# A change to a kernel

A Trainium2 kernel in raw Bass. Each change is traced through the code before it is run; then its result is given, and at the end why.

## The inputs

From the reference program:

~~~python
kernel_name = 'mk_decoder_postln_d2_seqx_r4_08af53'
~~~

The reference program's inputs, by name, type and shape:

~~~text
x: float32 [4, 1024, 256]
ctx_1024: float32 [4, 77, 256]
L0_attn_Wq: float32 [256, 256]
L0_attn_Wk: float32 [256, 256]
L0_attn_Wv: float32 [256, 256]
L0_attn_Wf: float32 [256, 16]
L0_attn_Wbet: float32 [256, 16]
L0_attn_Wo: float32 [256, 256]
L0_attn_delta: float32 [16]
L0_attn_lamb_params: float32 [256]
L0_attn_norm_weight: float32 [256]
L0_attn_gate_w1: float32 [256, 16]
L0_attn_gate_w2: float32 [16, 256]
L0_ffn_w_gate: float32 [1024, 256]
L0_ffn_w_up: float32 [1024, 256]
L0_ffn_w_down: float32 [256, 1024]
L1_attn_Wq: float32 [256, 256]
L1_attn_Wk: float32 [256, 256]
L1_attn_Wv: float32 [256, 256]
L1_attn_Wo: float32 [256, 256]
L1_attn_bo: float32 [256]
L1_attn_wk_comp: float32 [16]
L1_attn_wv_comp: float32 [16]
L1_attn_pe: float32 [16, 256]
L1_attn_Wg: float32 [256, 3]
L1_attn_bg: float32 [3]
L1_xattn_Wq: float32 [256, 256]
L1_xattn_Wk: float32 [256, 256]
L1_xattn_Wv: float32 [256, 256]
L1_xattn_gru_wih: float32 [768, 256]
L1_xattn_gru_whh: float32 [768, 256]
L1_xattn_gru_bih: float32 [768]
L1_xattn_gru_bhh: float32 [768]
L1_xattn_slot_norm_w: float32 [256]
L1_xattn_input_norm_w: float32 [256]
L1_ffn_w1_w: float32 [1024, 256]
L1_ffn_w1_s: float32 [1024]
L1_ffn_w2_w: float32 [1024, 256]
L1_ffn_w2_s: float32 [1024]
L1_ffn_h1_w: float32 [1024, 1024]
L1_ffn_h1_s: float32 [1024]
L1_ffn_h2_w: float32 [1024, 1024]
L1_ffn_h2_s: float32 [1024]
L1_ffn_w3_w: float32 [256, 1024]
L1_ffn_w3_s: float32 [256]
~~~

## The kernel

This version passes the check below. Parts that the changes do not touch are left out, as marked.

~~~python
from contextlib import ExitStack
import concourse.bass as bass
import numpy as np
from concourse import mybir
F32 = mybir.dt.float32
BF16 = mybir.dt.bfloat16
ALU = mybir.AluOpType
ACT = mybir.ActivationFunctionType
AX = mybir.AxisListType
P = 128
B, S, D = 4, 1024, 256
C = D // P
T = B * S
W = 512
NT = T // W
M = 77
INNER = 1024
CI = INNER // P
H, DH = 16, 16
EPS_LN = 1e-5
ONE = 1
STAGES = (1, 2, 3, 4, 5, 6)
class Stage:
    def __init__(self, nc, name):
        self.nc, self.name, self.memory, self.counters = nc, name, ExitStack(), []
    def sb(self, name, shape, dt=F32):
        return self.memory.enter_context(self.nc.sbuf_tensor(f"{self.name}_{name}", shape, dt))
    def ps(self, name, shape=(P, W), dt=F32):
        return self.memory.enter_context(self.nc.psum_tensor(f"{self.name}_{name}", list(shape), dt))
    def sem(self, name):
        self.counters.append(self.memory.enter_context(self.nc.semaphore(f"{self.name}_{name}")))
        return self.counters[-1]
    def shared_out(self, act):
        share = -(-len(self.counters) // 4)
        with self.nc.Block() as block:
            for k, engine in enumerate((block.vector, block.scalar, block.gpsimd, block.sync)):
                @engine
                def _(eng, mine=self.counters[k * share:(k + 1) * share]):
                    for sem in mine:
                        act(eng, sem)
    def start_counters(self):
        self.shared_out(lambda eng, sem: eng.sem_inc(sem, ONE))
    def close(self):
        self.shared_out(lambda eng, sem: eng.sem_clear(sem))
        self.memory.close()
def load_stream(nc, xf, x_in):
    st = Stage(nc, "load")
    x_here = st.sem("x_here")
    with nc.Block() as block:
        @block.sync
        def _(sp):
            for b in range(B):
                sp.dma_start(xf[:, :, b * S:(b + 1) * S], x_in[:, :, b * S:(b + 1) * S]).then_inc(x_here, 16)
            sp.wait_ge(x_here, 16 * B)
    st.close()
def store_stream(nc, xf, x_out):
    st = Stage(nc, "store")
    x_out_done = st.sem("x_out_done")
    with nc.Block() as block:
        @block.sync
        def _(sp):
            for b in range(B):
                sp.dma_start(x_out[:, :, b * S:(b + 1) * S], xf[:, :, b * S:(b + 1) * S]).then_inc(x_out_done, 16)
            sp.wait_ge(x_out_done, 16 * B)
# ... lines 65 to 133 stand in the diff
    ctx_sb = st.sb("ctx", [M, B, D])
    ctxT_sb = st.sb("ctxT", [P, C, B * M])
    gel = st.sb("gelu", [M, 2, W])
    g = st.sb("g", [M, 2, W])
    ps_h = [st.ps(f"h{k}") for k in range(2)]
    ps_o = [[st.ps(f"o{k}{c}") for c in range(C)] for k in range(2)]
    ctx_here, h_done, gelu_done, g_done = (st.sem(n) for n in ("ctx_here", "h_done", "gelu_done", "g_done"))
    o_done, add_done = st.sem("o_done"), st.sem("add_done")
    cols = [slice(t * W, (t + 1) * W) for t in range(NT)]
    with nc.Block() as block:
# ... lines 144 to 148 left out
        def _(pe):
            pe.wait_ge(ctx_here, 32)
            def out(t):
                b = t * W // S
# ... lines 153 to 158 left out
            for t in range(NT):
                b = t * W // S
                if t >= 2:
                    pe.wait_ge(g_done, t - 1)
                for c in range(C):
                    mm = pe.matmul(ps_h[t % 2][0:M, :], ctxT_sb[:, c, b * M:(b + 1) * M], xf[:, c, cols[t]],
# ... lines 165 to 168 left out
            out(NT - 1)
        @block.scalar
        def _(act):
            for t in range(NT):
# ... lines 173 to 177 left out
        def _(dve):
            def add(t):
                for c in range(C):
                    dve.wait_ge(o_done, C * t + c + 1)
                    dve.tensor_tensor(xf[:, c, cols[t]], ps_o[t % 2][c][:], xf[:, c, cols[t]], ALU.add).then_inc(add_done, 1)
            for t in range(NT):
# ... lines 184 to 191 left out
def ternary_ffn(nc, xf, w1T, w2T, h1T, h2T, w3T, scales):
    st = Stage(nc, "ffn1")
# ... lines 194 to 203 left out
    ps = [st.ps(f"bank{k}") for k in range(8)]
    w_here = [st.sem(f"w_here{k}") for k in range(5)]
    x_ready, x_added = st.sem("x_ready"), st.sem("x_added")
    gate_done, up_done, silu_done, gated = (st.sem(n) for n in ("gate_done", "up_done", "silu_done", "gated"))
    mix1_done, gelu1_done, mix2_done, gelu2_done, out_done = (
        st.sem(n) for n in ("mix1_done", "gelu1_done", "mix2_done", "gelu2_done", "out_done"))
    st.start_counters()
    with nc.Block() as block:
# ... lines 212 to 220 left out
        def _(pe):
# ... lines 222 to 224 left out
            with pe.Fori(0, NT) as t:
                pe.wait_ge(x_ready, ONE + t + 1)
                for m in range(CI):
                    rows = slice(m * P, (m + 1) * P)
# ... lines 229 to 251 left out
                pe.wait_ge(x_added, ONE + t * C)
# ... lines 253 to 258 left out
        def _(act):
            act.wait_ge(w_here[1], ONE + 16)
            with act.Fori(0, NT) as t:
                for m in range(CI):
                    act.wait_ge(gate_done, ONE + t * CI + m + 1)
                    act.wait_ge(gated, ONE + t * CI + max(m - 1, 0))
                    act.activation(silu[:, m % 2, :], ps[m % 2][:], ACT.Silu, scale=sc[:, m:m + 1]).then_inc(silu_done, 1)
                for m in range(CI):
                    act.wait_ge(mix1_done, ONE + t * CI + m + 1)
                    act.activation(hb[:, m, :], ps[4 + m % 2][:], ACT.Gelu,
                                   scale=sc[:, 2 * CI + m:2 * CI + m + 1]).then_inc(gelu1_done, 1)
                act.wait_ge(mix1_done, ONE + t * CI + CI)
                for m in range(CI):
                    act.wait_ge(mix2_done, ONE + t * CI + m + 1)
                    act.activation(ha[:, m, :], ps[4 + m % 2][:], ACT.Gelu,
                                   scale=sc[:, 3 * CI + m:3 * CI + m + 1]).then_inc(gelu2_done, 1)
        @block.vector
        def _(dve):
            dve.wait_ge(w_here[1], ONE + 16)
            with dve.Fori(0, NT) as t:
                dve.wait_ge(up_done, ONE + t * CI)
                dve.wait_ge(x_added, ONE + t * C)
                dve.tensor_copy(xt[:], xf[:, :, bass.ts(t, W)]).then_inc(x_ready, 1)
                dve.wait_ge(out_done, ONE + t * C)
                for m in range(CI):
                    dve.wait_ge(silu_done, ONE + t * CI + m + 1)
                    dve.wait_ge(up_done, ONE + t * CI + m + 1)
                    dve.scalar_tensor_tensor(out=ha[:, m, :], in0=ps[2 + m % 2][:], scalar=sc[:, CI + m:CI + m + 1],
                                             in1=silu[:, m % 2, :], op0=ALU.mult, op1=ALU.mult).then_inc(gated, 1)
                for c in range(C):
                    dve.wait_ge(out_done, ONE + t * C + c + 1)
                    dve.scalar_tensor_tensor(out=xf[:, c, bass.ts(t, W)], in0=ps[6 + c][:],
                                             scalar=sc[:, 4 * CI + c:4 * CI + c + 1], in1=xt[:, c, :],
                                             op0=ALU.mult, op1=ALU.add).then_inc(x_added, 1)
    st.close()
def slot_attention(nc, xf, io, mean_w, eps):
    G3 = 3 * D
    ROUNDS = 3
    TW = S // W
    RMS_EPS = eps[:, 1:2]
    st = Stage(nc, "slot")
    ctxT = st.sb("ctxT", [P, C, B * M])
    wkT, wq, wvT = st.sb("wkT", [P, C, D]), st.sb("wq", [P, C, D]), st.sb("wvT", [P, C, D])
    wihT, whhT = st.sb("wihT", [P, C, G3]), st.sb("whhT", [P, C, G3])
    vecs = st.sb("vectors", [P, 2 * C + 12])
    bias = st.sb("bias", [P, 8])
    sq = st.sb("ctx_square", [P, C, B * M])
    rinv = st.sb("ctx_inverse", [P, B * M])
    root = st.sb("ctx_root", [P, B * M])
    pn = st.sb("ctx_normed", [P, C, B * M])
    kT, vT = st.sb("kT", [P, C, B * M]), st.sb("vT", [P, C, B * M])
# ... lines 310 to 323 stand in the diff
    hid, new = st.sb("hidden", [P, 2, W]), st.sb("new", [P, 2, W])
    pre, arg = st.sb("reset_hidden", [P, 2, W]), st.sb("new_argument", [P, 2, W])
    dif, dif2 = st.sb("difference", [P, 2, W]), st.sb("gated_difference", [P, 2, W])
# ... lines 327 to 337 stand in the diff
        def _(sp):
            for dst, src in ((ctxT, "ctxT"), (wkT, "slot_wkT"), (wq, "slot_wq"), (wvT, "slot_wvT"), (wihT, "slot_wihT"),
                             (whhT, "slot_whhT"), (vecs, "slot_vectors")):
                sp.dma_start(dst[:], io[src]).then_inc(here, 16)
        @block.tensor
        def _(pe):
            pe.wait_ge(s["csq_done"], ONE + 1)
            for c in range(C):
                mm = pe.matmul(bank[0][:, 0:B * M], mean_w[:], sq[:, c, :], start=c == 0, stop=c == C - 1)
            mm.then_inc(s["cms_done"], 1)
            pe.wait_ge(s["pn_done"], ONE + C)
            for k, w in enumerate((wkT, wvT)):
                for m in range(C):
                    for c in range(C):
                        mm = pe.matmul(bank[1 + 2 * k + m][:, 0:B * M], w[:, c, m * P:(m + 1) * P], pn[:, c, :],
# ... lines 353 to 355 left out
            for m in range(C):
                for c in range(C):
                    mm = pe.matmul(bank[5 + m][:, 0:B * M], wq[:, c, m * P:(m + 1) * P], kT[:, c, :],
                                   start=c == 0, stop=c == C - 1)
                mm.then_inc(s["keys_done"], 1)
            for b in range(B):
                for h in range(2):
                    n = 2 * b + h
                    if n >= 2:
                        pe.wait_ge(s["vals_copied"], ONE + n - 1)
                    for c in range(C):
                        mm = pe.matmul(bank[1 + n % 2][0:M, 0:G3 // 2], vT[:, c, b * M:(b + 1) * M],
# ... lines 368 to 413 stand in the diff
            act.activation(sq[:], ctxT[:], ACT.Square).then_inc(s["csq_done"], 1)
            act.wait_ge(s["cms_done"], ONE + 1)
            act.activation(root[:], bank[0][:, 0:B * M], ACT.Sqrt, bias=RMS_EPS).then_inc(s["croot_done"], 1)
            for k, dst in enumerate((kT, vT)):
                for m in range(C):
                    act.wait_ge(s["kv_done"], ONE + 2 * k + m + 1)
                    act.copy(dst[:, m, :], bank[1 + 2 * k + m][:, 0:B * M]).then_inc(s["kv_copied"], 1)
            for b in range(B):
                for h in range(2):
                    n = 2 * b + h
                    act.wait_ge(s["vals_done"], ONE + n + 1)
# ... lines 425 to 483 stand in the diff
            dve.memset(ones_m[:], 1.0).then_inc(s["ones_set"], 1)
            dve.tensor_tensor(bias[:, 0:4], vecs[:, 4:8], vecs[:, 10:14], ALU.add).then_inc(s["bias_ready"], 1)
            dve.wait_ge(s["bias_ready"], ONE + 1)
            dve.tensor_scalar(bias[:, 0:4], bias[:, 0:4], 0.5, None, ALU.mult).then_inc(s["bias_ready"], 1)
            dve.tensor_copy(bias[:, 4:6], vecs[:, 8:10]).then_inc(s["bias_ready"], 1)
            dve.tensor_scalar(bias[:, 6:8], vecs[:, 14:16], 0.5, None, ALU.mult).then_inc(s["bias_ready"], 1)
            dve.wait_ge(s["croot_done"], ONE + 1)
            dve.reciprocal(rinv[:], root[:]).then_inc(s["cinv_done"], 1)
            dve.wait_ge(s["cinv_done"], ONE + 1)
            for c in range(C):
                dve.scalar_tensor_tensor(out=pn[:, c, :], in0=ctxT[:, c, :], scalar=vecs[:, C + c:C + c + 1],
                                         in1=rinv[:], op0=ALU.mult, op1=ALU.mult).then_inc(s["pn_done"], 1)
            for m in range(C):
                dve.wait_ge(s["keys_done"], ONE + m + 1)
# ... lines 498 to 556 stand in the diff
    TT = 128
    N = T // TT
    HALF = INNER // 2
    MAGIC = 1.5 * 2.0 ** 23
    st = Stage(nc, "ffn0")
    wf = [st.sb(f"w_float{k}", [P, 2 * INNER]) for k in range(3)]
    wq = [st.sb(f"w_tern{k}", [P, 2 * INNER], BF16) for k in range(3)]
# ... lines 564 to 579 left out
    ps_x = st.ps("xT", [P, D])
    ps_q = st.ps("xqT_bank", [P, C, TT], BF16)
    ps_g = [st.ps(f"gate{k}") for k in range(2)]
    ps_u = [st.ps(f"up{k}") for k in range(2)]
    ps_h = st.ps("hqT_bank", [P, CI, TT], BF16)
    ps_o = st.ps("out", [P, 2, D])
    names = ("here consts wsum_done wtot_done wm_done wstep wq_done x_copied x_turned xmax xstep xr_done xq_done xq_turned "
             "xqT_done gu_done silu_done h_done hmax hstep hr_done hq_done h_turned hqT_done down_done o_done o_turned "
             "added h_half").split()
    s = {n: st.sem(n) for n in names}
    def cols(n):
        return bass.ts(n, TT)
    st.start_counters()
    with nc.Block() as block:
        @block.sync
        def _(sp):
            for k, name in enumerate(("q_gateT", "q_upT", "q_downT")):
# ... lines 597 to 599 left out
        def _(pe):
# ... lines 601 to 605 left out
            def turn_x(n, u):
                pe.wait_ge(s["x_copied"], ONE + n + 1)
# ... lines 608 to 669 left out
        def _(act):
# ... lines 671 to 676 left out
            def copy_x(n, u):
                act.wait_ge(s["x_turned"], ONE + n)
                act.copy(xc[:, u, :, :], xf[:, :, cols(n)]).then_inc(s["x_copied"], 1)
            def round_x(n, u):
                act.wait_ge(s["xstep"], ONE + 5 * n + 5)
                act.wait_ge(s["xq_done"], ONE + n)
                act.activation(xr[:], ps_x[:], ACT.Identity, bias=magic[:], scale=xm[:, u, 3:4]).then_inc(s["xr_done"], 1)
# ... lines 684 to 692 left out
            def round_h(n, u):
                act.wait_ge(s["hstep"], ONE + 4 * n + 4)
                act.wait_ge(s["hq_done"], ONE + n)
                act.activation(hr[:], h[:], ACT.Identity, bias=magic[:], scale=hm[:, u, 3:4]).then_inc(s["hr_done"], 1)
# ... lines 697 to 700 left out
            def scale_o(n, u):
                act.wait_ge(s["down_done"], ONE + n + 1)
                act.wait_ge(s["o_turned"], ONE + n)
                act.activation(o[:], ps_o[:, 0, :], ACT.Copy, scale=hm[:, u, 4:5]).then_inc(s["o_done"], 1)
# ... lines 705 to 740 left out
        def _(dve):
# ... lines 742 to 744 left out
            dve.reciprocal(wscale[:], wmean[:]).then_inc(s["wstep"], 1)
# ... lines 746 to 824 left out
def sparse_attention(nc, xf, io, eps):
    QT, NQ, PAD = 128, S // 128, 64
    NB, SEL = S // 16, 16
    CS, WK = NB + SEL, PAD + QT
    WIN, KEYS = NB + WK, CS + WK
    G = 4
    UQ = 4
    NG = H // G
# ... lines 833 to 835 left out
    st = Stage(nc, "nsa")
# ... lines 837 to 882 left out
    prob = st.sb("prob", [P, 2, G * KEYS])
    pT, pTs = st.sb("probT", [P, 2, 2, G * QT]), st.sb("prob_selT", [G * SEL, 2, QT])
    outs = st.sb("outs", [P, 2, NG, OW])
    den, rden, rg = (st.sb(n, [P, NG * 3 * G]) for n in ("sum", "sum_inverse", "branch_weight"))
    wo3 = st.sb("weighted", [P, NG, 3 * G, DH])
    two = st.sb("comp_and_window", [P, NG, G, DH])
    att = st.sb("attention", [P, D])
# ... lines 890 to 902 left out
    s = {n: st.sem(n) for n in names}
# ... lines 904 to 906 left out
    LATE = ONE + 1
    AHEAD = ONE + NG
    with nc.Block() as block:
# ... lines 910 to 917 left out
        def _(pe_):
# ... lines 919 to 922 left out
            with pe_.Fori(0, B) as b:
                pe_.wait_ge(s["x_copied"], ONE + b + 1)
# ... lines 925 to 983 left out
                pe_.sem_inc(s["carrier"], 1)
                with pe_.Fori(0, NQ // UQ) as i:
                    n0 = b * NQ + i * UQ
                    k0 = n0 * NG
                    def scores(k):
                        t, g, u = k // NG, k % NG, k // NG % 2
                        if g == 0:
                            pe_.wait_ge(s["tile_copied"], ONE + (n0 + t) * 5 + 5)
# ... lines 992 to 994 left out
                        for j in range(G):
                            c, _, par = head(g, j)
                            rows = slice(32 * j, 32 * j + 32)
                            mm = pe_.matmul(S_[:, j, 0:KEYS], q_t[rows, u, c, :], k_t[rows, u, 2 * c + par, :], start=False, stop=True)
                        mm.then_inc(s["scores_done"], 1)
                    def turn(k):
# ... lines 1001 to 1007 left out
                        pe_.transpose(T_[0:G * SEL, 2, 0:QT], prob[:, u, G * WIN:], ident[:]).then_inc(s["turned"], 1)
# ... lines 1009 to 1020 left out
                    def turn_out(t, k):
                        pe_.wait_ge(s["att_done"], ONE + n0 + t + 1)
# ... lines 1023 to 1026 left out
                    def through_wo(t):
                        pe_.wait_ge(s["attT_moved"], ONE + n0 + t + 1)
# ... lines 1029 to 1049 left out
        def _(act):
            act.wait_ge(s["here"], ONE + 16 * len(loads))
            act.wait_ge(s["consts"], ONE + 9)
            with act.Fori(0, B) as b:
                act.wait_ge(s["x_added"], ONE + b * C * NQ)
                act.copy(xb[:, :, PAD:], xf[:, :, bass.ts(b, S)]).then_inc(s["x_copied"], 1)
                for r in range(4):
# ... lines 1057 to 1059 left out
                    for par in range(2):
                        act.activation(keo[:, m, par, PAD + t * W:PAD + (t + 1) * W], kr[:, m, x], ACT.Copy,
                                       scale=parity[:, par:par + 1]).then_inc(s["k_split"], 1)
# ... lines 1063 to 1085 left out
                act.sem_inc(s["carrier"], 1)
                with act.Fori(0, NQ // UQ) as i:
                    n0 = b * NQ + i * UQ
# ... lines 1089 to 1139 left out
                pool.sem_inc(s["carrier"], 1)
# ... lines 1141 to 1145 left out
                        pool.sem_inc(s["carrier"], 1)
# ... lines 1147 to 1151 left out
                        pool.sem_inc(s["carrier"], 1)
                        pool.tensor_copy(vcp_t[P - PAD:P, u, :, VA:], vprev[P - PAD:P, bass.ds(t, 1), :, :].rearrange("p o h d -> p (o h) d")).then_inc(s["tile_copied"], 1)
                        pool.wait_ge(s["tile_copied"], ONE + 5 * n + 5)
                        pool.sem_inc(s["carrier"], 1)
        @block.vector
        def _(dve):
# ... lines 1158 to 1174 left out
            with dve.Fori(0, B) as b:
# ... lines 1176 to 1206 left out
                dve.sem_inc(s["carrier"], 1)
                dve.max(top[:], imp[:]).then_inc(s["top_done"], 1)
                dve.wait_ge(s["top_done"], ONE + b + 1)
                dve.sem_inc(s["carrier"], 1)
# ... lines 1211 to 1236 left out
                dve.sem_inc(s["carrier"], 1)
                with dve.Fori(0, NQ // UQ) as i:
                    n0 = b * NQ + i * UQ
# ... lines 1240 to 1292 left out
def mesa_attention(nc, xf, io, eps):
# ... lines 1294 to 1300 left out
    st = Stage(nc, "mesa")
# ... lines 1302 to 1309 left out
    upto, after = st.sb("upto", [P, L]), st.sb("after", [P, L])
# ... lines 1311 to 1343 left out
    mult = st.sb("multipliers", [P, 2, DH, SYS])
# ... lines 1345 to 1376 left out
    def schedule(eng, core, ends):
        def group(g, ahead, u):
            n = None if g is None else g * SEG
            p = None if ahead is None else ahead * SEG
            plus = lambda m, k: None if m is None else m + k
            core(n, None, p, u, 0, None, g, None)
            ends(n, p, u, 0, n)
            core(plus(n, 1), p, plus(p, 1), u, 1, 0, g, g)
            ends(plus(n, 1), plus(p, 1), u, 1, plus(n, 1))
            core(None, plus(p, 1), None, u, None, 1, g, None)
        group(None, 0, 0)
        group(None, 1, 1)
        eng.sem_inc(s["carrier"], 1)
        with eng.Fori(0, NGRP // 2 - 1) as i:
            for u in range(2):
                group(2 * i + u, 2 * i + 2 + u, u)
        group(NGRP - 2, None, 0)
        group(NGRP - 1, None, 1)
    st.start_counters()
    with nc.Block() as block:
# ... lines 1397 to 1403 left out
                sp.sem_inc(s["carrier"], 1)
                sp.wait_ge(s["eft_done"], ONE + n + 1)
                sp.sem_inc(s["carrier"], 1)
                sp.wait_ge(s["d_mm"], ONE + 4 * n + 4)
                sp.sem_inc(s["carrier"], 1)
                sp.dma_start(ef_row, eFT[:, u, q, :]).then_inc(s["ef_row_here"], 16)
                sp.wait_ge(s["a_mm"], ONE + 8 * n + 8)
                sp.sem_inc(s["carrier"], 1)
# ... lines 1412 to 1562 left out
        def _(act):
# ... lines 1564 to 1649 left out
            def turn_solution(n):
# ... lines 1651 to 1653 left out
                for e in range(2):
                    act.activation(kbT[:, :, e, :], bk[6][:, 0:D].rearrange("p (c t) -> p c t", c=C), ACT.Copy,
                                   scale=parity[:, e:e + 1]).then_inc(s["kbt_done"], 1)
# ... lines 1657 to 1729 left out
        def _(pool):
# ... lines 1731 to 1753 left out
                pool.sem_inc(s["carrier"], 1)
# ... lines 1755 to 1765 left out
            def keys(n, u, q, before):
# ... lines 1767 to 1814 left out
                pool.sem_inc(s["carrier"], 1)
                x = xf[:, :, bass.ts(n, L)]
                pool.tensor_tensor(x, wo6[:], x, ALU.add).then_inc(s["x_added"], 1)
# ... lines 1818 to 1836 left out
        def _(dve):
# ... lines 1838 to 1842 left out
            def solve(g, u, base):
# ... lines 1844 to 1856 left out
                def row(k):
# ... lines 1858 to 1910 left out
                for k in range(DH - 2, -1, -1):
# ... lines 1912 to 1923 left out
                    if k:
                        upto_step(known)
                        part = step(dve.tensor_tensor(Yu[:, k - 1, :], Yu[:, k - 1, :], red[:], ALU.subtract))
# ... lines 1927 to 1934 left out
def decoder(nc, io, x_out):
    whole = Stage(nc, "all")
    xf = whole.sb("x", [P, C, T])
    mean_w = whole.sb("mean_w", [P, P])
    eps = whole.sb("eps", [P, 4])
# ... lines 1940 to 2053 left out
~~~

## The check

Each version is built for the chip and then run in the instruction-level simulator with its race detector on. The run must end, and the outputs must be finite and agree with the reference within bounds. A version can fail by a data race, a semaphore race, a deadlock, NaN or inf, wrong values, a read of memory that it has not written, or a refusal by the build. The simulator fills memory that was never written with NaN and refuses most reads of bytes that still belong to an earlier tile.

## Change 1, to the kernel above

~~~diff
--- before.py
+++ after.py
@@ -65,69 +65,62 @@
     st.close()
 def layer_norm(nc, name, xf, mean_w, eps_ln):
     st = Stage(nc, name)
-    cen = st.sb("centred", [P, 2, C, W])
     sq = st.sb("square", [P, 2, C, W])
-    sd = st.sb("deviation", [P, 2, W])
+    ln = st.sb("var_log", [P, NT, W])
     rs = st.sb("inverse", [P, 2, W])
-    ps_mean = [st.ps(f"mean{k}") for k in range(2)]
-    ps_var = [st.ps(f"var{k}") for k in range(2)]
+    ps_mean = [st.ps(f"mean{k}") for k in range(3)]
+    ps_var = [st.ps(f"var{k}") for k in range(3)]
     mean_done, cen_done, sq_done, var_done = (st.sem(n) for n in ("mean_done", "cen_done", "sq_done", "var_done"))
-    sd_done, rs_done, norm_done = (st.sem(n) for n in ("sd_done", "rs_done", "norm_done"))
+    ln_done, rs_done, norm_done = (st.sem(n) for n in ("ln_done", "rs_done", "norm_done"))
     cols = [slice(t * W, (t + 1) * W) for t in range(NT)]
     with nc.Block() as block:
         @block.tensor
         def _(pe):
             def var(t):
                 pe.wait_ge(sq_done, t + 1)
-                if t >= 2:
-                    pe.wait_ge(sd_done, t - 1)
-                for c in range(C):
-                    mm = pe.matmul(ps_var[t % 2][:], mean_w[:], sq[:, t % 2, c, :], start=c == 0, stop=c == C - 1)
+                if t >= 3:
+                    pe.wait_ge(ln_done, t - 2)
+                for c in range(C):
+                    mm = pe.matmul(ps_var[t % 3][:], mean_w[:], sq[:, t % 2, c, :], start=c == 0, stop=c == C - 1)
                 mm.then_inc(var_done, 1)
             for t in range(NT):
+                if t >= 3:
+                    pe.wait_ge(cen_done, t - 2)
+                for c in range(C):
+                    mm = pe.matmul(ps_mean[t % 3][:], mean_w[:], xf[:, c, cols[t]], start=c == 0, stop=c == C - 1)
+                mm.then_inc(mean_done, 1)
                 if t >= 2:
-                    pe.wait_ge(cen_done, t - 1)
-                for c in range(C):
-                    mm = pe.matmul(ps_mean[t % 2][:], mean_w[:], xf[:, c, cols[t]], start=c == 0, stop=c == C - 1)
-                mm.then_inc(mean_done, 1)
-                if t >= 1:
-                    var(t - 1)
+                    var(t - 2)
+            var(NT - 2)
             var(NT - 1)
         @block.vector
         def _(dve):
-            def scale(t):
-                dve.wait_ge(sd_done, t + 1)
-                if t >= 2:
-                    dve.wait_ge(norm_done, t - 1)
-                dve.reciprocal(rs[:, t % 2, :], sd[:, t % 2, :]).then_inc(rs_done, 1)
-                dve.wait_ge(rs_done, t + 1)
-                dve.tensor_tensor(xf[:, :, cols[t]], cen[:, t % 2, :, :],
-                                  rs[:, t % 2, :].unsqueeze(1).to_broadcast([P, C, W]), ALU.mult).then_inc(norm_done, 1)
             for t in range(NT):
                 dve.wait_ge(mean_done, t + 1)
-                if t >= 2:
-                    dve.wait_ge(norm_done, t - 1)
-                    dve.wait_ge(sq_done, t - 1)
-                dve.tensor_tensor(cen[:, t % 2, :, :], xf[:, :, cols[t]],
-                                  ps_mean[t % 2][:].unsqueeze(1).to_broadcast([P, C, W]), ALU.subtract).then_inc(cen_done, 1)
-                if t >= 1:
-                    scale(t - 1)
-            scale(NT - 1)
+                dve.tensor_tensor(xf[:, :, cols[t]], xf[:, :, cols[t]],
+                                  ps_mean[t % 3][:].unsqueeze(1).to_broadcast([P, C, W]), ALU.subtract).then_inc(cen_done, 1)
+            for t in range(NT):
+                dve.wait_ge(rs_done, t + 1)
+                dve.wait_ge(cen_done, t + 1)
+                dve.tensor_tensor(xf[:, :, cols[t]], xf[:, :, cols[t]],
+                                  rs[:, t % 2, :].unsqueeze(1).to_broadcast([P, C, W]), ALU.mult).then_inc(norm_done, 1)
         @block.scalar
         def _(act):
-            def root(t):
-                act.wait_ge(var_done, t + 1)
-                if t >= 2:
-                    act.wait_ge(rs_done, t - 1)
-                act.activation(sd[:, t % 2, :], ps_var[t % 2][:], ACT.Sqrt, bias=eps_ln[:, 0:1]).then_inc(sd_done, 1)
             for t in range(NT):
                 act.wait_ge(cen_done, t + 1)
                 if t >= 2:
                     act.wait_ge(var_done, t - 1)
-                act.activation(sq[:, t % 2, :, :], cen[:, t % 2, :, :], ACT.Square).then_inc(sq_done, 1)
-                if t >= 1:
-                    root(t - 1)
-            root(NT - 1)
+                act.activation(sq[:, t % 2, :, :], xf[:, :, cols[t]], ACT.Square).then_inc(sq_done, 1)
+                if t >= 2:
+                    act.activation(ln[:, t - 2, :], ps_var[(t - 2) % 3][:], ACT.Ln, bias=eps_ln[:, 0:1]).then_inc(ln_done, 1)
+            for t in (NT - 2, NT - 1):
+                act.wait_ge(var_done, t + 1)
+                act.activation(ln[:, t, :], ps_var[t % 3][:], ACT.Ln, bias=eps_ln[:, 0:1]).then_inc(ln_done, 1)
+            for t in range(NT):
+                act.wait_ge(ln_done, t + 1)
+                if t >= 2:
+                    act.wait_ge(norm_done, t - 1)
+                act.activation(rs[:, t % 2, :], ln[:, t, :], ACT.Exp, scale=-0.5).then_inc(rs_done, 1)
     st.close()
 def context_mixture(nc, xf, ctx, ctxT):
     st = Stage(nc, "mix")
@@ -310,14 +303,13 @@
     keys = st.sb("keys", [P, C, B * M])
     vals = st.sb("values", [M, B, G3])
     key_b, val_b = st.sb("key_b", [P, C, M]), st.sb("val_b", [M, G3])
-    slots = [st.sb(f"slots{k}", [P, C, S]) for k in range(2)]
+    slots = [st.sb(f"slots{k}", [P, C, T]) for k in range(2)]
     ssq = st.sb("slot_square", [P, C, S])
-    sroot = st.sb("slot_root", [M, S])
     srs = st.sb("slot_inverse", [M, S])
     score = st.sb("score", [M, S])
     prob = st.sb("prob", [M, S])
     attn = st.sb("attn", [M, S])
-    den = st.sb("mass", [M, S])
+    minv = st.sb("mass_inverse", [M, S])
     mx, nmx, zsum, zinv = (st.sb(n, [M, 1]) for n in ("top", "minus_top", "sum", "sum_inverse"))
     ones_m = st.sb("ones", [M, M])
     gate_r, gate_z = st.sb("reset", [P, 2, W]), st.sb("update", [P, 2, W])
@@ -327,11 +319,34 @@
     bank = [st.ps(f"bank{k}") for k in range(8)]
     here = st.sem("inputs_here")
     names = ("bias_ready csq_done cms_done croot_done cinv_done pn_half pn_done kv_done kv_copied keys_done keys_copied "
-             "vals_done vals_copied ones_set row_ready slots_square ms_done sroot_done srs_done scores_done scaled top_done "
-             "minus_done prob_done zinv_done attn_done mass_done mass_moved attn_normed hid_done reset_done update_done "
-             "cell_done pre_done arg_done new_done dif_done dif2_done slots_done x_copied mass_inv_done x_added").split()
+             "vals_done vals_copied ones_set key_ready val_ready carrier slots_square ms_done ms_ln srs_done scores_done scaled top_done "
+             "minus_done prob_done zinv_done attn_done mass_done mass_ln minv_done attn_normed hid_done reset_done update_done "
+             "cell_done pre_done arg_done new_done dif_done dif2_done slots_done x_added").split()
     s = {n: st.sem(n) for n in names}
-    HALVES = ROUNDS * TW * C
+    HALVES = TW * C
+    LATE = ONE + 1
+    current = [xf] + slots
+    def half_tile(b, k):
+        t, m = k // C, k % C
+        return m, bass.ds(b * S + t * W, W)
+    def schedule(eng, attention, cell):
+        def unit(n, r, b, a, ra, ba):
+            if a is not None:
+                attention(0, a, ra, ba)
+            for k in range(HALVES):
+                cell(n, r, b, k)
+                if a is not None:
+                    attention(k + 1, a, ra, ba)
+        for part in range(HALVES + 1):
+            attention(part, 0, 0, 0)
+        for r in range(ROUNDS):
+            eng.sem_inc(s["carrier"], 1)
+            with eng.Fori(0, B - 1) as b:
+                unit(r * B + b, r, b, r * B + b + 1, r, b + 1)
+            if r < ROUNDS - 1:
+                unit(r * B + B - 1, r, B - 1, (r + 1) * B, r + 1, 0)
+            else:
+                unit(r * B + B - 1, r, B - 1, None, None, None)
     st.start_counters()
     with nc.Block() as block:
         @block.sync
@@ -368,46 +383,52 @@
                                        wihT[:, c, h * (G3 // 2):(h + 1) * (G3 // 2)], start=c == 0, stop=c == C - 1)
                     mm.then_inc(s["vals_done"], 1)
             pe.wait_ge(s["ones_set"], ONE + 1)
-            with pe.Fori(0, B) as b:
-                pe.wait_ge(s["row_ready"], ONE + 2 * b + 2)
-                for r in range(ROUNDS):
-                    n0 = b * ROUNDS + r
-                    cur = slots[(r + 1) % 2]
-                    pe.wait_ge(s["slots_square"], ONE + n0 + 1)
-                    pe.wait_ge(s["slots_done"], ONE + b * HALVES + r * TW * C)
+            pe.wait_ge(s["keys_copied"], ONE + C)
+            pe.wait_ge(s["vals_copied"], ONE + 2 * B)
+            def attention(part, a, r, b):
+                cur = current[r]
+                if part == 1:
+                    pe.wait_ge(s["slots_square"], ONE + a + 1)
+                    pe.wait_ge(s["mass_ln"], ONE + TW * a)
                     for t in range(TW):
                         for c in range(C):
-                            mm = pe.matmul(bank[t][0:M, :], mean_w[:, 0:M], ssq[:, c, t * W:(t + 1) * W],
+                            mm = pe.matmul(bank[4 + t][0:M, :], mean_w[:, 0:M], ssq[:, c, t * W:(t + 1) * W],
                                            start=c == 0, stop=c == C - 1)
                         mm.then_inc(s["ms_done"], 1)
+                    pe.wait_ge(s["scaled"], ONE + TW * a)
+                    pe.wait_ge(s["key_ready"], ONE + a + 1)
+                    for t in range(TW):
                         for c in range(C):
-                            mm = pe.matmul(bank[2 + t][0:M, :], key_b[:, c, :], cur[:, c, t * W:(t + 1) * W],
+                            mm = pe.matmul(bank[6 + t][0:M, :], key_b[:, c, :], cur[:, c, bass.ds(b * S + t * W, W)],
                                            start=c == 0, stop=c == C - 1)
                         mm.then_inc(s["scores_done"], 1)
-                    pe.wait_ge(s["attn_done"], ONE + n0 + 1)
+                if part == 3:
+                    pe.wait_ge(s["attn_done"], ONE + a + 1)
+                    pe.wait_ge(s["ms_ln"], ONE + TW * (a + 1))
                     for t in range(TW):
-                        pe.matmul(bank[t][0:M, :], ones_m[:], attn[:, t * W:(t + 1) * W], start=True, stop=True) \
+                        pe.matmul(bank[4 + t][0:M, :], ones_m[:], attn[:, t * W:(t + 1) * W], start=True, stop=True) \
                             .then_inc(s["mass_done"], 1)
-                    pe.wait_ge(s["attn_normed"], ONE + n0 + 1)
-                    for t in range(TW):
-                        for m in range(C):
-                            k = t * C + m
-                            j = b * HALVES + r * TW * C + k
-                            if k >= 2:
-                                pe.wait_ge(s["arg_done"], ONE + j - 1)
-                                pe.wait_ge(s["update_done"], ONE + j - 1)
-                            x = slice(t * W, (t + 1) * W)
-                            q = bank[4 * (k % 2):4 * (k % 2) + 4]
-                            for g in range(2):
-                                rows = slice(g * D + m * P, g * D + (m + 1) * P)
-                                for c in range(C):
-                                    pe.matmul(q[g][:], whhT[:, c, rows], cur[:, c, x], start=c == 0, stop=False)
-                                pe.matmul(q[g][:], val_b[:, rows], prob[:, x], start=False, stop=True).then_inc(s["cell_done"], 1)
-                            rows = slice(2 * D + m * P, 2 * D + (m + 1) * P)
-                            for c in range(C):
-                                mm = pe.matmul(q[2][:], whhT[:, c, rows], cur[:, c, x], start=c == 0, stop=c == C - 1)
-                            mm.then_inc(s["cell_done"], 1)
-                            pe.matmul(q[3][:], val_b[:, rows], prob[:, x], start=True, stop=True).then_inc(s["cell_done"], 1)
+            def cell(n, r, b, k):
+                cur, j = current[r], n * HALVES + k
+                m, x = half_tile(b, k)
+                rows = [slice(g * D + m * P, g * D + (m + 1) * P) for g in range(3)]
+                def hidden(q, g, stop):
+                    for c in range(C):
+                        mm = pe.matmul(bank[q][:], whhT[:, c, rows[g]], cur[:, c, x], start=c == 0, stop=stop and c == C - 1)
+                    return mm
+                tx = slice(k // C * W, (k // C + 1) * W)
+                pe.wait_ge(s["hid_done"], ONE + j)
+                hidden(2, 2, True).then_inc(s["cell_done"], 1)
+                for g, read in enumerate((s["reset_done"], s["update_done"])):
+                    pe.wait_ge(read, ONE + j)
+                    hidden(g, g, False)
+                    if k == 0 and g == 0:
+                        pe.wait_ge(s["val_ready"], ONE + n + 1)
+                        pe.wait_ge(s["attn_normed"], ONE + n + 1)
+                    pe.matmul(bank[g][:], val_b[:, rows[g]], prob[:, tx], start=False, stop=True).then_inc(s["cell_done"], 1)
+                pe.wait_ge(s["arg_done"], ONE + j)
+                pe.matmul(bank[3][:], val_b[:, rows[2]], prob[:, tx], start=True, stop=True).then_inc(s["cell_done"], 1)
+            schedule(pe, attention, cell)
         @block.scalar
         def _(act):
             act.wait_ge(here, ONE + 16 * 7)
@@ -425,59 +446,74 @@
                     act.copy(vals[:, b, h * (G3 // 2):(h + 1) * (G3 // 2)], bank[1 + n % 2][0:M, 0:G3 // 2]) \
                         .then_inc(s["vals_copied"], 1)
             act.wait_ge(s["bias_ready"], ONE + 4)
-            with act.Fori(0, B) as b:
-                for r in range(ROUNDS):
-                    n0 = b * ROUNDS + r
-                    cur = slots[(r + 1) % 2]
-                    act.wait_ge(s["slots_done"], ONE + b * HALVES + r * TW * C)
-                    if r == 0:
-                        act.wait_ge(s["x_copied"], ONE + b + 1)
-                    act.wait_ge(s["ms_done"], ONE + TW * n0)
-                    act.activation(ssq[:], cur[:], ACT.Square).then_inc(s["slots_square"], 1)
+            def attention(part, a, r, b):
+                if part == 0:
+                    if r >= 1:
+                        act.wait_ge(s["slots_done"], LATE + HALVES * (a - B + 1))
+                    act.wait_ge(s["ms_done"], ONE + TW * a)
+                    act.activation(ssq[:], current[r][:, :, bass.ds(b * S, S)], ACT.Square).then_inc(s["slots_square"], 1)
+                if part == 1:
                     for t in range(TW):
-                        act.wait_ge(s["ms_done"], ONE + TW * n0 + t + 1)
-                        act.wait_ge(s["srs_done"], ONE + TW * n0)
-                        act.activation(sroot[:, t * W:(t + 1) * W], bank[t][0:M, :], ACT.Sqrt, bias=eps[0:M, 1:2]) \
-                            .then_inc(s["sroot_done"], 1)
-                    act.wait_ge(s["minus_done"], ONE + n0 + 1)
+                        x = slice(t * W, (t + 1) * W)
+                        act.wait_ge(s["ms_done"], ONE + TW * a + t + 1)
+                        act.wait_ge(s["scaled"], ONE + TW * a)
+                        act.activation(srs[:, x], bank[4 + t][0:M, :], ACT.Ln, bias=eps[0:M, 1:2]).then_inc(s["ms_ln"], 1)
+                    for t in range(TW):
+                        x = slice(t * W, (t + 1) * W)
+                        act.wait_ge(s["ms_ln"], ONE + TW * a + t + 1)
+                        act.activation(srs[:, x], srs[:, x], ACT.Exp, scale=-0.5).then_inc(s["srs_done"], 1)
+                if part == 2:
+                    act.wait_ge(s["minus_done"], ONE + a + 1)
+                    act.wait_ge(s["mass_done"], ONE + TW * a)
+                    act.wait_ge(s["attn_normed"], ONE + a)
                     act.activation(attn[:], score[:], ACT.Exp, bias=nmx[:], accum_out=zsum[:]).then_inc(s["prob_done"], 1)
-                    for k in range(TW * C):
-                        j = b * HALVES + r * TW * C + k
-                        q = bank[4 * (k % 2):4 * (k % 2) + 4]
-                        m = k % C
-                        act.wait_ge(s["cell_done"], ONE + 4 * j + 1)
-                        if k >= 2:
-                            act.wait_ge(s["slots_done"], ONE + j - 1)
-                        act.activation(gate_r[:, k % 2, :], q[0][:], ACT.Tanh, bias=bias[:, m:m + 1], scale=0.5) \
-                            .then_inc(s["reset_done"], 1)
-                        act.wait_ge(s["cell_done"], ONE + 4 * j + 2)
-                        act.activation(gate_z[:, k % 2, :], q[1][:], ACT.Tanh, bias=bias[:, C + m:C + m + 1], scale=0.5) \
-                            .then_inc(s["update_done"], 1)
-                        act.wait_ge(s["cell_done"], ONE + 4 * j + 3)
-                        act.activation(hid[:, k % 2, :], q[2][:], ACT.Identity, bias=bias[:, 6 + m:7 + m], scale=0.5) \
-                            .then_inc(s["hid_done"], 1)
-                        act.wait_ge(s["arg_done"], ONE + j + 1)
-                        act.activation(new[:, k % 2, :], arg[:, k % 2, :], ACT.Tanh).then_inc(s["new_done"], 1)
+                if part == 3:
+                    for t in range(TW):
+                        x = slice(t * W, (t + 1) * W)
+                        act.wait_ge(s["mass_done"], ONE + TW * a + t + 1)
+                        act.wait_ge(s["attn_normed"], ONE + a)
+                        act.activation(minv[:, x], bank[4 + t][0:M, :], ACT.Ln, bias=eps[0:M, 1:2]).then_inc(s["mass_ln"], 1)
+                    act.wait_ge(s["mass_ln"], ONE + TW * (a + 1))
+                    act.activation(minv[:], minv[:], ACT.Exp, scale=-1.0).then_inc(s["minv_done"], 1)
+            def cell(n, r, b, k):
+                m, j = k % C, n * HALVES + k
+                act.wait_ge(s["cell_done"], ONE + 4 * j + 1)
+                act.wait_ge(s["slots_done"], LATE + j - 1)
+                act.activation(hid[:, k % 2, :], bank[2][:], ACT.Identity, bias=bias[:, 6 + m:7 + m], scale=0.5) \
+                    .then_inc(s["hid_done"], 1)
+                act.wait_ge(s["cell_done"], ONE + 4 * j + 2)
+                act.activation(gate_r[:, k % 2, :], bank[0][:], ACT.Tanh, bias=bias[:, m:m + 1], scale=0.5).then_inc(s["reset_done"], 1)
+                act.wait_ge(s["cell_done"], ONE + 4 * j + 3)
+                act.activation(gate_z[:, k % 2, :], bank[1][:], ACT.Tanh, bias=bias[:, C + m:C + m + 1], scale=0.5) \
+                    .then_inc(s["update_done"], 1)
+                act.wait_ge(s["arg_done"], ONE + j + 1)
+                act.activation(new[:, k % 2, :], arg[:, k % 2, :], ACT.Tanh).then_inc(s["new_done"], 1)
+            schedule(act, attention, cell)
         @block.gpsimd
         def _(pool):
-            with pool.Fori(0, B) as b:
-                pool.wait_ge(s["keys_copied"], ONE + C)
-                pool.wait_ge(s["vals_copied"], ONE + 2 * B)
-                pool.wait_ge(s["scores_done"], ONE + b * ROUNDS * TW)
-                pool.wait_ge(s["cell_done"], ONE + b * HALVES * 4)
-                pool.tensor_copy(key_b[:], keys[:, :, bass.ts(b, M)]).then_inc(s["row_ready"], 1)
-                pool.tensor_copy(val_b[:], vals[:, b, :]).then_inc(s["row_ready"], 1)
-                for r in range(ROUNDS):
-                    cur, nxt = slots[(r + 1) % 2], slots[r % 2]
-                    for k in range(TW * C):
-                        t, m = k // C, k % C
-                        j = b * HALVES + r * TW * C + k
-                        x = slice(t * W, (t + 1) * W)
-                        pool.wait_ge(s["new_done"], ONE + j + 1)
-                        if k >= 2:
-                            pool.wait_ge(s["dif2_done"], ONE + j - 1)
-                        pool.tensor_tensor(dif[:, k % 2, :], cur[:, m, x], new[:, k % 2, :], ALU.subtract) \
-                            .then_inc(s["dif_done"], 1)
+            pool.sem_inc(s["dif2_done"], LATE - ONE)
+            pool.sem_inc(s["slots_done"], LATE - ONE)
+            pool.wait_ge(s["keys_copied"], ONE + C)
+            pool.wait_ge(s["vals_copied"], ONE + 2 * B)
+            def attention(part, a, r, b):
+                if part == 0:
+                    pool.wait_ge(s["scores_done"], ONE + TW * a)
+                    pool.sem_inc(s["carrier"], 1)
+                    pool.tensor_copy(key_b[:], keys[:, :, bass.ds(b * M, M)]).then_inc(s["key_ready"], 1)
+                    pool.wait_ge(s["key_ready"], ONE + a + 1)
+            def cell(n, r, b, k):
+                if k == 0:
+                    pool.wait_ge(s["cell_done"], ONE + 4 * HALVES * n)
+                    pool.sem_inc(s["carrier"], 1)
+                    pool.tensor_copy(val_b[:], vals[:, bass.ds(b, 1), :].rearrange("p o x -> p (o x)")).then_inc(s["val_ready"], 1)
+                    pool.wait_ge(s["val_ready"], ONE + n + 1)
+                m, x = half_tile(b, k)
+                j = n * HALVES + k
+                pool.wait_ge(s["new_done"], ONE + j + 1)
+                pool.wait_ge(s["dif2_done"], LATE + j - 1)
+                pool.sem_inc(s["carrier"], 1)
+                pool.tensor_tensor(dif[:, k % 2, :], current[r][:, m, x], new[:, k % 2, :], ALU.subtract).then_inc(s["dif_done"], 1)
+            schedule(pool, attention, cell)
         @block.vector
         def _(dve):
             dve.wait_ge(here, ONE + 16 * 7)
@@ -498,59 +534,50 @@
                 dve.tensor_scalar(keys[:, m, :], bank[5 + m][:, 0:B * M], vecs[:, m:m + 1], float(D) ** -0.5,
                                   ALU.mult, ALU.mult).then_inc(s["keys_copied"], 1)
             dve.wait_ge(s["bias_ready"], ONE + 4)
-            with dve.Fori(0, B) as b:
-                dve.wait_ge(s["cell_done"], ONE + b * HALVES * 4)
-                dve.wait_ge(s["dif_done"], ONE + b * HALVES)
-                dve.tensor_copy(slots[1][:], xf[:, :, bass.ts(b, S)]).then_inc(s["x_copied"], 1)
-                for r in range(ROUNDS):
-                    n0 = b * ROUNDS + r
-                    nxt = slots[r % 2]
+            def attention(part, a, r, b):
+                if part == 1:
+                    dve.wait_ge(s["prob_done"], ONE + a)
                     for t in range(TW):
                         x = slice(t * W, (t + 1) * W)
-                        dve.wait_ge(s["sroot_done"], ONE + TW * n0 + t + 1)
-                        dve.reciprocal(srs[:, x], sroot[:, x]).then_inc(s["srs_done"], 1)
-                        dve.wait_ge(s["srs_done"], ONE + TW * n0 + t + 1)
-                        dve.wait_ge(s["scores_done"], ONE + TW * n0 + t + 1)
-                        dve.tensor_tensor(score[:, x], bank[2 + t][0:M, :], srs[:, x], ALU.mult).then_inc(s["scaled"], 1)
-                    dve.wait_ge(s["scaled"], ONE + TW * (n0 + 1))
+                        dve.wait_ge(s["srs_done"], ONE + TW * a + t + 1)
+                        dve.wait_ge(s["scores_done"], ONE + TW * a + t + 1)
+                        dve.tensor_tensor(score[:, x], bank[6 + t][0:M, :], srs[:, x], ALU.mult).then_inc(s["scaled"], 1)
+                    dve.wait_ge(s["scaled"], ONE + TW * (a + 1))
                     dve.tensor_reduce(mx[:], score[:], AX.X, ALU.max).then_inc(s["top_done"], 1)
-                    dve.wait_ge(s["top_done"], ONE + n0 + 1)
+                    dve.wait_ge(s["top_done"], ONE + a + 1)
                     dve.tensor_scalar(nmx[:], mx[:], -1.0, None, ALU.mult).then_inc(s["minus_done"], 1)
-                    dve.wait_ge(s["prob_done"], ONE + n0 + 1)
+                if part == 2:
+                    dve.wait_ge(s["prob_done"], ONE + a + 1)
                     dve.reciprocal(zinv[:], zsum[:]).then_inc(s["zinv_done"], 1)
-                    dve.wait_ge(s["zinv_done"], ONE + n0 + 1)
+                    dve.wait_ge(s["zinv_done"], ONE + a + 1)
                     dve.tensor_scalar(attn[:], attn[:], zinv[:], None, ALU.mult).then_inc(s["attn_done"], 1)
-                    for t in range(TW):
-                        x = slice(t * W, (t + 1) * W)
-                        dve.wait_ge(s["mass_done"], ONE + TW * n0 + t + 1)
-                        dve.tensor_scalar(den[:, x], bank[t][0:M, :], 1e-6, None, ALU.add).then_inc(s["mass_moved"], 1)
-                    dve.wait_ge(s["mass_moved"], ONE + TW * (n0 + 1))
-                    dve.reciprocal(srs[:], den[:]).then_inc(s["mass_inv_done"], 1)
-                    dve.wait_ge(s["mass_inv_done"], ONE + n0 + 1)
-                    dve.tensor_tensor(prob[:], attn[:], srs[:], ALU.mult).then_inc(s["attn_normed"], 1)
-                    for k in range(TW * C):
-                        t, m = k // C, k % C
-                        j = b * HALVES + r * TW * C + k
-                        x = slice(t * W, (t + 1) * W)
-                        q = bank[4 * (k % 2):4 * (k % 2) + 4]
-                        dve.wait_ge(s["reset_done"], ONE + j + 1)
-                        dve.wait_ge(s["hid_done"], ONE + j + 1)
-                        dve.scalar_tensor_tensor(out=pre[:, k % 2, :], in0=gate_r[:, k % 2, :], scalar=1.0,
-                                                 in1=hid[:, k % 2, :], op0=ALU.add, op1=ALU.mult).then_inc(s["pre_done"], 1)
-                        dve.wait_ge(s["pre_done"], ONE + j + 1)
-                        dve.wait_ge(s["cell_done"], ONE + 4 * j + 4)
-                        dve.scalar_tensor_tensor(out=arg[:, k % 2, :], in0=q[3][:], scalar=bias[:, 4 + m:5 + m],
-                                                 in1=pre[:, k % 2, :], op0=ALU.add, op1=ALU.add).then_inc(s["arg_done"], 1)
-                        dve.wait_ge(s["dif_done"], ONE + j + 1)
-                        dve.wait_ge(s["update_done"], ONE + j + 1)
-                        dve.scalar_tensor_tensor(out=dif2[:, k % 2, :], in0=gate_z[:, k % 2, :], scalar=1.0,
-                                                 in1=dif[:, k % 2, :], op0=ALU.add, op1=ALU.mult).then_inc(s["dif2_done"], 1)
-                        dve.wait_ge(s["dif2_done"], ONE + j + 1)
-                        dve.scalar_tensor_tensor(out=nxt[:, m, x], in0=dif2[:, k % 2, :], scalar=0.5,
-                                                 in1=new[:, k % 2, :], op0=ALU.mult, op1=ALU.add).then_inc(s["slots_done"], 1)
-                dve.wait_ge(s["slots_done"], ONE + (b + 1) * HALVES)
-                dve.tensor_tensor(xf[:, :, bass.ts(b, S)], xf[:, :, bass.ts(b, S)], slots[0][:], ALU.add) \
-                    .then_inc(s["x_added"], 1)
+                if part == 3:
+                    dve.wait_ge(s["minv_done"], ONE + a + 1)
+                    dve.wait_ge(s["cell_done"], ONE + 4 * HALVES * a)
+                    dve.tensor_tensor(prob[:], attn[:], minv[:], ALU.mult).then_inc(s["attn_normed"], 1)
+            def cell(n, r, b, k):
+                m, x = half_tile(b, k)
+                j = n * HALVES + k
+                dve.wait_ge(s["reset_done"], ONE + j + 1)
+                dve.wait_ge(s["hid_done"], ONE + j + 1)
+                dve.scalar_tensor_tensor(out=pre[:, k % 2, :], in0=gate_r[:, k % 2, :], scalar=1.0,
+                                         in1=hid[:, k % 2, :], op0=ALU.add, op1=ALU.mult).then_inc(s["pre_done"], 1)
+                dve.wait_ge(s["pre_done"], ONE + j + 1)
+                dve.wait_ge(s["cell_done"], ONE + 4 * j + 4)
+                dve.scalar_tensor_tensor(out=arg[:, k % 2, :], in0=bank[3][:], scalar=bias[:, 4 + m:5 + m],
+                                         in1=pre[:, k % 2, :], op0=ALU.add, op1=ALU.add).then_inc(s["arg_done"], 1)
+                dve.wait_ge(s["dif_done"], ONE + j + 1)
+                dve.wait_ge(s["update_done"], ONE + j + 1)
+                dve.scalar_tensor_tensor(out=dif2[:, k % 2, :], in0=gate_z[:, k % 2, :], scalar=1.0,
+                                         in1=dif[:, k % 2, :], op0=ALU.add, op1=ALU.mult).then_inc(s["dif2_done"], 1)
+                dve.wait_ge(s["dif2_done"], LATE + j + 1)
+                dve.scalar_tensor_tensor(out=slots[r % 2][:, m, x], in0=dif2[:, k % 2, :], scalar=0.5,
+                                         in1=new[:, k % 2, :], op0=ALU.mult, op1=ALU.add).then_inc(s["slots_done"], 1)
+                if r == ROUNDS - 1 and k == HALVES - 1:
+                    dve.wait_ge(s["slots_done"], LATE + HALVES * (n + 1))
+                    row = bass.ds(b * S, S)
+                    dve.tensor_tensor(xf[:, :, row], xf[:, :, row], slots[r % 2][:, :, row], ALU.add).then_inc(s["x_added"], 1)
+            schedule(dve, attention, cell)
             dve.wait_ge(s["x_added"], ONE + B)
     st.close()
 def quantised_ffn(nc, xf, io, eps):
~~~

### Trace

1. Hunks in order.
 - layer_norm: `cen` and `sd` go, `ln` [P, 8, W] comes, three banks each for mean and variance, centring in place in `xf`, Sqrt plus reciprocal become Ln plus Exp.
 - slot buffers: `slots` grow to [P, C, T]; `sroot` goes; `den` becomes `minv`.
 - slot names and `schedule`: new semaphores, HALVES = 4, LATE = 2, round-major units n = r*4 + b, attention of unit n+1 between the cells of unit n.
 - PE: cells in banks 0-3, attention in banks 4-7.
 - ACT: Ln/Exp for both inverses. Pool: `key_b`, `val_b`, `dif`. DVE: `attention` and `cell`, then `xf` added in round 2.

2. layer_norm, PE against ACT. PE runs mean 0, 1, 2, var 0, mean 3, var 1, ..., mean 7, var 5, var 6, var 7. `pe.wait_ge(cen_done, t - 2)` at t=3 asks for 1, the centring that read bank 0. var(3) asks for ln_done 1, the Ln that read variance bank 0. ACT at t=2 waits var_done 1 before it overwrites `sq` slot 0, and the same wait covers the Ln of tile 0. PE reaches var(0) after mean 2, which has no bank wait. At t=7 ACT asks for var_done 6 (var 5), issued after mean 7, which asks for cen_done 5. DVE's first loop waits only on means. No cycle.

3. Can DVE scale `xf` tile t while ACT still squares it? The norm waits `rs_done, t + 1`; Exp t waits ln_done t+1; Ln t follows var_done t+1; var t waits sq_done t+1. Square t is therefore complete. Mean t read the tile before `mean_done`, and `cen_done, t + 1` covers DVE's own earlier write. `rs` slot reuse waits norm_done t-1. Closed. Six one-bank tiles fit eight banks. Exp(-0.5·Ln(var+eps)) is the inverse root, with a positive Ln argument.

4. SBUF of the slot stage, in bytes per partition.
 - `ctxT` 2464, three weights 6144, `wihT`/`whhT` 12288, `vecs` 64, `bias` 32: 20992.
 - `sq` 2464, `rinv` and `root` 2464, `pn` 2464, `kT`/`vT` 4928: 33312.
 - `keys` 2464, `vals` 12288, `key_b` 616, `val_b` 3072: 51752.
 - `slots` 65536: 117288. `ssq` 8192 and `srs`, `score`, `prob`, `attn`, `minv` 20480: 145960.
 - Four columns 16, `ones_m` 308: 146284. Eight gate buffers 32768: 179052.
 - `xf` 32768, `mean_w` 512, `eps` 16: 212348.

 The Trainium skill's SBUF page gives 224 KiB less 16 KiB of descriptor scratch, about 208 KiB, or 212992. The remainder is a few hundred bytes; rounding each tensor to 32 bytes would cost 196 more. The printed allocations fit. Whether the left-out lines of `decoder` hold anything else is not visible, so a narrow risk remains.

5. Which slots does each round use? `current` is xf, slots0, slots1; the output is `slots[r % 2]`: slots0, slots1, slots0. Round 2 reads slots1 and writes slots0, which only round 1 read, four units earlier. `xf` row b is added after its round 2. The final add reads slots0. Order and data agree.

6. Counters with LATE. The block starts at 1; Pool raises `dif2_done` and `slots_done` to 2. ACT's `slots_done, LATE + j - 1` is 1 at j=0, 2 at j=1, and 3 at j=2 (cell 0 finished). Two engines raise these counters: can DVE's first increment stand in for Pool's? DVE's dif2 0 waits dif_done 2, from a Pool instruction after the `sem_inc`, and slots 0 comes later still. The value 2 can only be Pool's. At j=47 the wait is 48, cell 45. Since HALVES is even, k%2 equals j%2, so `hid`, gates, `new` and `dif` reuse are covered.

7. PE cells. Order is bank 2, bank 0, bank 1, bank 3, giving counts 4j+1 to 4j+4; ACT reads hid at +1, reset at +2, update at +3, and DVE reads bank 3 at +4. Matching. Each bank's rewrite waits its reader of j-1 (`hid_done`, `reset_done`, `update_done`, `arg_done` at ONE + j). Every group has start on its first matmul and is alone in its bank. The handover from the prologue: `vals_copied` ONE+8 frees banks 1 and 2 and `keys_copied` ONE+2 frees 5 and 6; bank 0's root reader precedes `pn_done`; the kv copies precede the vals copies on ACT, whose queue the skill's TensorE page calls strict FIFO.

8. Attention banks and buffers. ms writes 4 and 5 after `mass_ln` ONE+2a; mass writes them after `ms_ln` ONE+2(a+1); scores write 6 and 7 after `scaled` ONE+2a. `srs` is overwritten after `scaled` ONE+2a, and its in-place Exp waits `ms_ln`. `attn` waits the previous mass and `attn_normed`; `score` and `nmx` wait `prob_done` ONE+a; `minv` waits `attn_normed` ONE+a. `key_b` waits `scores_done` ONE+2a, `val_b` waits `cell_done` ONE+16n. `ssq` waits `ms_done` ONE+2a. All are the right previous user.

9. Suspected cycle: DVE part 3 for a=n+1 runs before DVE's cell 3 of n, yet waits `cell_done, ONE + 4 * HALVES * a`, PE's last matmul of cell 3. For n=0, a=1 that is 17. PE cell 3 (j=3) waits hid, reset, update and arg at 4, i.e. cell 2, which DVE has already issued. PE part 3 before it waits `attn_done` 2 from DVE part 2, also earlier, and `ms_ln` 5 from ACT part 1. So PE reaches 17 without DVE's cell 3. ACT part 3 needs `mass_done` 4 and 5 from PE, and `attn_normed` 2 of unit 0. No cycle.

10. Next unit: PE cell 0 of n=1 waits `val_ready` 3 and `attn_normed` 3. Pool's part 0 for a=2 first waits `scores_done` 5, done by PE part 1 in unit 0; `val_b` then waits cell_done 17. DVE's normalisation was above. Reachable. Unit n=3 (r=0, b=3), a=4: ACT waits slots_done 2+4·1 = 6, all of unit 0. Last unit n=11: a is None, so no attention is issued.

11. Dependence of round r+1 reads on DVE's slots: ACT waits `slots_done`, PE waits `slots_square`, Pool's `new_done` descends from PE's cells. The xf add waits LATE + 4(n+1), own increments; its earlier xf readers all belong to round 0. x_added rises in three loop trips plus the tail: ONE+4 matches `ONE + B`.

12. Legality and values. Pool touches SBUF only; each DVE op has at most one PSUM input; Ln reads PSUM with an SBUF bias. The mass offset is now `eps[0:M, 1:2]` in place of 1e-6; where `eps` is filled is left out, so equality cannot be confirmed. Ln's argument stays positive wherever that eps is positive. Exp(-Ln) stands for the reciprocal at table accuracy; the skill gives exp about 165 ULP, small for a final comparison.

13. No ordering fault or cycle was found. The riskiest new access is the overwrite of `prob` for the next unit, closed by `dve.wait_ge(s["cell_done"], ONE + 4 * HALVES * a)`. The residual risks are the thin SBUF margin and the unseen eps value. The forecast is a pass.

Verdict before the run: it passes the check (chance of passing: 77 in 100).

### Result

The version passed the check.

## Why change 1 passed

A near version failed with a data race:

~~~text
PsumBankConflict: PSUM bank conflict (core 0): PE WRITE(slot_bank5) and the earlier DVE READ(slot_bank5) both use PSUM bank 5, partitions 0-31, and nothing orders them: the earlier instruction is DVE instruction #14 and engine PE is only synchronized with DVE instructions through #13.
[cut]
~~~

From that version to this one:

~~~diff
--- before.py
+++ after.py
@@ -20,5 +20,5 @@
 EPS_LN = 1e-5
 ONE = 1
-STAGES = (5,)
+STAGES = (1, 2, 3, 4, 5, 6)
 class Stage:
     def __init__(self, nc, name):
@@ -384,4 +384,6 @@
                     mm.then_inc(s["vals_done"], 1)
             pe.wait_ge(s["ones_set"], ONE + 1)
+            pe.wait_ge(s["keys_copied"], ONE + C)
+            pe.wait_ge(s["vals_copied"], ONE + 2 * B)
             def attention(part, a, r, b):
                 cur = current[r]
~~~

The weakest place is the handover from the prologue to the new schedule. DVE reads banks 5 and 6 in the `keys` `tensor_scalar` (`bank[5 + m]`). The first PE attention work then writes `bank[4 + t]`, banks 4 and 5, in `ms_done`'s matmuls, before PE reaches `key_ready`. The waits just before them, `slots_square` at `ONE + 1` and `mass_ln` at `ONE`, say nothing about DVE's read.

The line `pe.wait_ge(s["keys_copied"], ONE + C)` asks for 3, so both reads have completed. The near version lacks it, and its message gives exactly this: "PE WRITE(slot_bank5) and the earlier DVE READ(slot_bank5)", with PE synchronized only through #13. The pair is likely the t=1 ms matmul and the m=0 key scaling. The `vals_copied` wait added beside it is likely already implied, since ACT squares after its copies.

Before the change, Pool waited `keys_copied` before `row_ready`, and PE waited `row_ready` before any ms matmul. The change left `key_ready` after the ms matmuls, which protects bank 6 but not bank 5.

The deciding rule is that two engines on one PSUM bank and quadrant need an order. It is in the message, and the Trainium skill's PSUM page states it too.

On a chip. No chip run of this version is shown, and a pass in the simulator leaves that open.

The trace in hindsight. The forecast was right. Step 7 decided it: it closed the bank handover with `keys_copied` ONE+2 freeing banks 5 and 6, the wait whose absence broke the near version.

Step 9 is false in one number: "PE part 3 before it waits `attn_done` 2". With a=1 the line `ONE + a + 1` gives 3. DVE part 2 for a=1 still supplies it earlier, so the absence of a cycle stands.

The SBUF sum recounts to 212348, leaving a few hundred bytes. The pass settles its fit and, within the check's bounds, the unseen `eps` offset of step 12. Both had rested on left-out lines.

To carry over. When a schedule is rewritten so that a wait such as `row_ready` is replaced by a later one, list every prologue read of each PSUM bank and check that the first new PE write to that bank waits for it.
